# A change to a kernel

A Trainium2 kernel in Tile for eight cores. Each change is traced through the code before it is run; then its result is given, and at the end why.

## The inputs

From the reference program:

~~~python
kernel_name = 'mk_pixart_resid_d2_seqx_r8_2afe81'
~~~

The reference program's inputs, by name, type and shape, before any split over the cores:

~~~text
x: bfloat16 [2, 512, 128]
ctx_1024: bfloat16 [2, 77, 128]
condB_tau: bfloat16 [2]
fside_BxS2_0: bfloat16 [2, 77]
L0_xcond_Wq: bfloat16 [128, 128]
L0_xcond_bq: bfloat16 [128]
L0_xcond_Wk: bfloat16 [128, 128]
L0_xcond_bk: bfloat16 [128]
L0_xcond_Wv: bfloat16 [128, 128]
L0_xcond_bv: bfloat16 [128]
L0_xcond_Wo: bfloat16 [128, 128]
L0_xcond_bo: bfloat16 [128]
L0_ffn_gate_W: bfloat16 [8, 128]
L0_ffn_gate_b: bfloat16 [8]
L0_ffn_wi_W: bfloat16 [512, 128]
L0_ffn_wi_b: bfloat16 [512]
L0_ffn_wo_W: bfloat16 [128, 512]
L0_ffn_wo_b: bfloat16 [128]
L0_ffn_lora_A: bfloat16 [8, 4, 128]
L0_ffn_lora_B: bfloat16 [8, 512, 4]
L1_xcond_Wq: bfloat16 [128, 128]
L1_xcond_bq: bfloat16 [128]
L1_xcond_Wk: bfloat16 [128, 128]
L1_xcond_bk: bfloat16 [128]
L1_xcond_Wv: bfloat16 [128, 128]
L1_xcond_bv: bfloat16 [128]
L1_xcond_Wo: bfloat16 [128, 128]
L1_xcond_bo: bfloat16 [128]
L1_ffn_switch_w: bfloat16 [128, 8]
L1_ffn_switch_b: bfloat16 [8]
L1_ffn_w1: bfloat16 [8, 128, 512]
L1_ffn_b1: bfloat16 [8, 512]
L1_ffn_w2: bfloat16 [8, 512, 128]
L1_ffn_b2: bfloat16 [8, 128]
~~~

## The kernel

This version passes the check below.

~~~python
from contextlib import ExitStack
import ml_dtypes
import numpy as np
import concourse.bass as bass
from concourse import mybir
BF = mybir.dt.bfloat16
F32 = mybir.dt.float32
ACT = mybir.ActivationFunctionType
ALU = mybir.AluOpType
AX = mybir.AxisListType
H, SK, D, NE, F = 16, 77, 128, 8, 512
SP_ = 80
GROUPS = [(0, 480, 0, 6), (480, 400, 6, 5), (880, 400, 11, 5)]
CHUNKS = [(0, 1, 2), (3, 4, 5), (6, 7, 8, 9)]
C = 130
def input_shard_spec():
    return {
        "x": ("core_a", ("core_b", "hbm"), None),
        "ctx_1024": ("core_a", None, None),
        "condB_tau": ("core_a",),
        "fside_BxS2_0": ("core_a", None),
    }
def _constants():
    bf = ml_dtypes.bfloat16
    p = np.arange(128)
    col = np.arange(1280)
    head, key = col // SP_, col % SP_
    oh = ((p[:, None] - 1 == head[None, :]) & (key < SK)[None, :])
    bm = np.zeros((128, 10, 128), bool)
    for j in range(10):
        row = 128 * j + p
        bm[:, j, :] = (row[:, None] // SP_ == p[None, :] // 8) & (row % SP_ < SK)[:, None]
    c = np.zeros((128, C + 257), np.float32)
    c[:, 0:128] = np.eye(128) - 1.0 / 128
    c[:, 129] = 1.0 / 128
    c[:, C:C + 128] = oh[:, 384:512]
    c[:, C + 128:C + 256] = oh[:, 768:896]
    root = np.float32(np.sqrt(128e-5))
    c[0, C + 256] = np.float32(bf(root))
    c[1, C + 256] = root - c[0, C + 256]
    return oh.astype(bf), bm.reshape(128, 1280).astype(bf), c.astype(bf)
def kernel(tc, ins, outs):
    nc = tc.nc
    with ExitStack() as es:
        cp = es.enter_context(tc.sbuf_pool(name="const", bufs=1))
        pp = es.enter_context(tc.psum_pool(name="ps", bufs=1))
        with tc.manual_schedule():
            acc = body(tc, ins, cp, pp)
        every = cp.tile([64, 8, 2, D], BF, name="every")
        dst = outs[0][:, :, :].rearrange("b s d -> (b s) d").rearrange("(r h p b) d -> h p r (b d)", r=8, h=2, b=2)
        with tc.collective(replica_groups=[list(range(8))], shared_outs=[every[:]], sems=2) as cc:
            for h in range(2):
                cc.remote_dma_broadcast_einops(every[h * 32:(h + 1) * 32], acc[h * 64:(h + 1) * 64], remote_sem=cc.sems[h],
                                               repeat="R (p b) f -> S p R b f", sizes={"b": 2})
            for h in range(2):
                cc.wait_inc(cc.sems[h], 16, acquire=[every[h * 32:(h + 1) * 32]])
        for h in range(2):
            nc.sync.dma_start(out=dst[h], in_=every[h * 32:(h + 1) * 32].rearrange("p r b d -> p r (b d)"))
def body(tc, ins, cp, pp):
    nc = tc.nc
    V, A, P, T = nc.vector, nc.scalar, nc.gpsimd, nc.tensor
    def sb(shape, dt, n):
        return cp.tile(shape, dt, name=n)
    nb = [0]
    def bank(tag):
        nb[0] += 1
        return pp.tile([128, 512], F32, name=f"{tag}_{nb[0]}", tag=tag)
    def mm(o, l, r, start, stop):
        return T.matmul(o, l, r, start=start, stop=stop, skip_group_check=True)
    def dma(e, o, i):
        e.dma_start(out=o, in_=i)
    SPQ, ACQ, PQ = nc.sync, nc.scalar, nc.gpsimd
    oh_c, bm_c, c_c = (nc.inline_tensor(a, name=f"cst{i}") for i, a in enumerate(_constants()))
    W = {k: sb([128, D], BF, "n_" + k) for k in [f"L{i}_xcond_W{c}" for i in range(2) for c in "qkvo"]}
    x_b, ctx = sb([128, D], BF, "x_b"), sb([128, D], BF, "ctx")
    hm16, hmD, ohd = sb([128, H], BF, "hm16"), sb([128, 1280], BF, "hmD"), sb([128, 1280], BF, "ohd")
    bmD, cst = sb([128, 10, D], BF, "bmD"), sb([128, C + 257], BF, "cst")
    c0b, c1b = sb([128, 1], BF, "c0b"), sb([128, 6], BF, "c1b")
    rows = sb([128, 3, D], BF, "rows")
    ga, wi, wo = sb([128, D], BF, "ga"), sb([128, 4, D], BF, "wi"), sb([128, 128, 4], BF, "wo")
    bn, bn2 = sb([128, NE, 4, 4], BF, "bn"), sb([128, 4, NE, 4], BF, "bn2")
    bT = sb([128, 128, 4], BF, "bT")
    gbB, sbB = sb([128, 8], BF, "gbB"), sb([128, 8], BF, "sbB")
    b1 = sb([128, 128, 4], BF, "b1")
    b2z = sb([128, D], BF, "b2z")
    sw = sb([128, 8], BF, "sw")
    w1 = sb([128, NE, 128, 4], BF, "w1")
    w2 = sb([128, NE, 4, D], BF, "w2")
    ident = sb([128, 128], BF, "ident")
    ones_w = sb([128, 128], BF, "ones_w")
    zt = sb([128, 8, 128], BF, "zt")
    nm = [zt[:, g, :] for g in range(3)]
    msk, lt, gal, oh1, wd = (zt[:, g, :] for g in range(3, 8))
    cen = cst[:, 0:C]
    lA = sb([33, 128], BF, "lA")
    ctxT = sb([128, 3, SP_], BF, "ctxT")
    ks = [sb([128, SP_], BF, f"ks{i}") for i in range(2)]
    ones0 = ident[:, 0:1].broadcast_to([128, 128])
    ones_d = sb([128, 128], BF, "ones_d")
    col = lambda k: ins[k][:].unsqueeze(1)
    row = lambda k: ins[k][:].unsqueeze(0)
    flat = lambda t: t.rearrange("p f c -> p (f c)")
    row3 = ohd[0:1, :].rearrange("p (h s) -> p h s", h=H)
    wz = sb([128, 128], BF, "wz")
    V.memset(wz[:], 0.0)
    V.memset(ones_w[:], 1.0)
    V.memset(ctx[64:128, :], 0.0)
    V.memset(rows[:], 0.0)
    V.memset(ohd[:], 0.0)
    V.memset(zt[:].rearrange("p a b -> p (a b)"), 0.0)
    V.memset(ctxT[:], 0.0)
    eps = sb([128, 1], F32, "eps")
    V.memset(eps[:], 1e-5)
    for i in range(2):
        V.memset(ks[i][:, SK:], 0.0)
    for g in range(3):
        V.memset(nm[g][:, 0:1], 1.0)
    V.memset(msk[:, 32:33], 1.0)
    def spread(e, h0, hn):
        o = hmD[:, h0 * SP_:(h0 + hn) * SP_].rearrange("p (h s) -> p h s", s=SP_)
        i = hm16[:, h0:h0 + hn].unsqueeze(2).broadcast_to([128, hn, SP_])
        (e.copy if e is A else e.tensor_copy)(out=o, in_=i)
    A.preload_act_table_set("natural_log_exp_and_others")
    st, mv, rstd = sb([128, 6], F32, "st"), sb([128, 2], F32, "mv"), sb([128, 1], F32, "rstd0")
    lnv = sb([128, 1], F32, "lnv0")
    P.affine_select(out=ident[:], in_=ones_w[:], pattern=[[-1, 128]], compare_op=ALU.is_equal, fill=0.0, base=0, channel_multiplier=1)
    dma(PQ, c0b[:], ins["condB_tau"][:].unsqueeze(0).broadcast_to([128, 1]))
    dma(SPQ, x_b[:], ins["x"][0])
    V.bn_stats(out=st[:], in_=x_b[:])
    V.bn_aggr(out=mv[:], in_=st[:])
    dma(PQ, row3[:, :, 0:SK], ins["fside_BxS2_0"][:, :].unsqueeze(1).broadcast_to([1, H, SK]))
    P.affine_select(out=hm16[:], in_=ones_w[:, 0:H], pattern=[[-8, H]], compare_op=ALU.is_ge, fill=0.0, base=0, channel_multiplier=1)
    P.affine_select(out=hm16[:], in_=hm16[:], pattern=[[8, H]], compare_op=ALU.is_ge, fill=0.0, base=7, channel_multiplier=-1)
    A.activation(out=lnv[:], in_=mv[:, 1:2], func=ACT.Ln, bias=eps[:], scale=1.0)
    A.activation(out=rstd[:], in_=lnv[:], func=ACT.Exp, scale=-0.5)
    spread(P, 0, 6)
    spread(P, 6, 5)
    P.memset(ga[:], 0.0)
    dma(PQ, rows[0:1, 2, :], row("L1_xcond_bk"))
    dma(PQ, c1b[:, 0:1], col("L0_xcond_bo"))
    dma(PQ, c1b[:, 1:2], col("L0_xcond_bv"))
    P.memset(lA[32:33, :], 1.0)
    P.memset(wd[0:1, :], 1.0 / D)
    P.memset(ones_d[:], 1.0 / D)
    L = lambda k: dma(SPQ, W[k][:], ins[k][:, :])
    L("L0_xcond_Wk")
    dma(SPQ, ctx[0:SK, :], ins["ctx_1024"][0])
    L("L0_xcond_Wq")
    dma(SPQ, rows[0:1, 0, :], row("L0_xcond_bk"))
    dma(SPQ, rows[0:1, 1, :], row("L0_xcond_bq"))
    dma(SPQ, ohd[1:17, :], oh_c[1:17, :])
    L("L0_xcond_Wv")
    dma(SPQ, bmD[:].rearrange("p j d -> p (j d)"), bm_c[:, :])
    dma(SPQ, cst[:], c_c[:, :])
    L("L0_xcond_Wo")
    L("L1_xcond_Wk")
    dma(SPQ, wi[:], ins["L0_ffn_wi_W"][:, :].rearrange("(p c) d -> p c d", c=4))
    dma(SPQ, ga[0:32, :], ins["L0_ffn_lora_A"][:, :, :].rearrange("e r d -> (e r) d"))
    dma(SPQ, ga[32:40, :], ins["L0_ffn_gate_W"][:, :])
    L("L1_xcond_Wq")
    dma(SPQ, c1b[:, 3:4], col("L1_xcond_bq"))
    dma(SPQ, bn[:].rearrange("p e c r -> p e (c r)"), ins["L0_ffn_lora_B"][:, :, :].rearrange("e (p c) r -> p e (c r)", c=4))
    dma(SPQ, flat(wo[:]), ins["L0_ffn_wo_W"][:, :])
    dma(SPQ, gbB[:], ins["L0_ffn_gate_b"][:].unsqueeze(0).broadcast_to([128, 8]))
    P.memset(bT[:], 0.0)
    dma(SPQ, flat(bT[32:33]), ins["L0_ffn_wi_b"][:].unsqueeze(0))
    dma(SPQ, c1b[:, 2:3], col("L0_ffn_wo_b"))
    for k in ("Wv", "Wo"):
        L("L1_xcond_" + k)
    for i, k in enumerate(("L1_xcond_bv", "L1_xcond_bo")):
        dma(SPQ, c1b[:, 4 + i:5 + i], col(k))
    dma(SPQ, sw[:], ins["L1_ffn_switch_w"][:, :])
    dma(SPQ, sbB[:], ins["L1_ffn_switch_b"][:].unsqueeze(0).broadcast_to([128, 8]))
    def warm(b, n):
        for _ in range(n):
            mm(b[:, 0:128], wz[:], wz[:], True, True)
    class Attention:
        def __init__(self, i):
            self.i = i
            self.sc = [bank(f"sc{g}") for g in range(3)]
            self.pt = sb([128, 10, 128], BF, f"pt{i}")
            self.nmT = [sb([128, 128], BF, f"nmT{i}{g}") for g in range(3)]
        def bias(self, g):
            c0, cn, _, _ = GROUPS[g]
            mm(self.sc[g][:, 0:cn], ones0, ohd[:, c0:c0 + cn], True, False)
        def score(self, g, xT, km):
            c0, cn, _, _ = GROUPS[g]
            mm(self.sc[g][:, 0:cn], xT, km[:, c0:c0 + cn], self.i == 1, True)
        def top(self, g):
            c0, cn, h0, hn = GROUPS[g]
            V.tensor_reduce(out=nm[g][:, 1 + h0:1 + h0 + hn], in_=self.sc[g][:, 0:cn].rearrange("p (h s) -> p h s", s=SP_)[:, :, 0:SK],
                            axis=AX.X, op=ALU.max, negate=True)
        def st_begin(self):
            self.sct = [bank(f"st{g}") for g in range(3)]
        def st_main(self, g, xT, km):
            for n, j in enumerate(CHUNKS[g]):
                mm(self.sct[g][:, n * 128:(n + 1) * 128], km[:, j * 128:(j + 1) * 128], xT, n == 0, False)
        def nm_T(self, g, e):
            o = bank(f"sc{g}")[:, 0:128]
            mm(o, nm[g], ident[:], True, True)
            if e is A:
                A.copy(out=self.nmT[g][:], in_=o)
            else:
                V.tensor_copy(out=self.nmT[g][:], in_=o)
        def sub(self, g):
            for n, j in enumerate(CHUNKS[g]):
                o = self.sct[g][:, n * 128:(n + 1) * 128]
                if n == 0 and g > 0:
                    mm(o, cst[:, C + (g - 1) * 128:C + g * 128], self.nmT[g - 1][:], False, False)
                mm(o, ohd[:, j * 128:(j + 1) * 128], self.nmT[g][:], False, True)
        def exp(self, g):
            ch = CHUNKS[g]
            w = len(ch) * 128
            A.activation(out=self.pt[:, ch[0]:ch[-1] + 1, :].rearrange("p j t -> p (j t)"), in_=self.sct[g][:, 0:w],
                         func=ACT.Exp, scale=float(8.0 ** -0.5))
        def sums(self, g):
            if g == 0:
                self.sm = bank("sc0")
            for j in CHUNKS[g]:
                mm(self.sm[:, 0:128], bmD[:, j, :], self.pt[:, j, :], j == 0, j == 9)
        def av(self, g):
            if g == 0:
                self.os = bank("sc2")
            for j in CHUNKS[g]:
                mm(self.os[:, 0:128], vbd[self.i][:, j, :], self.pt[:, j, :], j == 0, j == 9)
        def bias_out(self, S, ST, bo, bv):
            self.S, self.ST = S, ST
            bo, bv = bo.broadcast_to([128, 128]), bv.broadcast_to([128, 128])
            mm(S, bo, cen, False, False)
            mm(S, bv, woT[self.i][:], False, False)
            mm(ST, cen[:, 0:128], bo, False, False)
            mm(ST, woT[self.i][:, 0:128], bv, False, False)
        def finish(self):
            i = self.i
            ls, at = sb([128, 128], F32, f"ls{i}"), sb([128, 128], BF, f"at{i}")
            A.activation(out=self.sm[:, 128:256], in_=self.sm[:, 0:128], func=ACT.Ln)
            A.activation(out=ls[:], in_=self.sm[:, 128:256], func=ACT.Exp, scale=-1.0)
            V.tensor_tensor(out=at[:], in0=self.os[:, 0:128], in1=ls[:], op=ALU.mult)
            mm(self.S, at[:], woT[i][:], False, True)
            mm(self.ST, woT[i][:, 0:128], at[:], False, True)
    wkT = [sb([128, D], BF, f"wkT{i}") for i in range(2)]
    wvT = [sb([128, D], BF, f"wvT{i}") for i in range(2)]
    woT = [sb([128, C], BF, f"woT{i}") for i in range(2)]
    kbd = [sb([128, 1280], BF, f"kbd{i}") for i in range(2)]
    vun = [sb([128, 5, D], BF, f"vun{i}") for i in range(2)]
    vbd = [sb([128, 10, D], BF, f"vbd{i}") for i in range(2)]
    wqT, tau = sb([128, D], BF, "wqT"), sb([128, 1], F32, "tau")
    ctxTf = ctxT[:].rearrange("p r s -> p (r s)")
    def tr(o, src, w=128, start=True):
        mm(o[:, 0:w], src, ident[:] if w == 128 else cen, start, True)
        return o[:, 0:w]
    def key(i, b):
        mm(b[:, 0:SK], wkT[i][:], ctxTf[:, 0:SK], i == 0, False)
        mm(b[:, 0:SK], rows[:, i * 2, :], ones_w[:, 0:SK], False, True)
        V.tensor_scalar(out=ks[i][:, 0:SK], in0=b[:, 0:SK], scalar1=tau[:], scalar2=None, op0=ALU.mult)
    def key_bd(i, e, h0, hn):
        e.tensor_tensor(out=kbd[i][:, h0 * SP_:(h0 + hn) * SP_].rearrange("p (h s) -> p h s", s=SP_),
                        in0=ks[i][:].unsqueeze(1).broadcast_to([128, hn, SP_]),
                        in1=hmD[:, h0 * SP_:(h0 + hn) * SP_].rearrange("p (h s) -> p h s", s=SP_), op=ALU.mult)
    def value(i, o, j, start):
        off = (128 * j) % SP_
        mm(o, ctxTf[:, off:off + 128], wvT[i][:], start, True)
    def v_mask(i, e, j0, n):
        e.tensor_tensor(out=vbd[i][:, j0:j0 + n, :], in0=vun[i][:, j0 % 5:j0 % 5 + n, :], in1=bmD[:, j0:j0 + n, :], op=ALU.mult)
    xn0, xn0T, xT, qT = sb([128, D], BF, "xn0"), sb([128, D], BF, "xn0T"), sb([128, D], BF, "xT"), sb([128, D], BF, "qT")
    wb = bank("st2")
    warm(wb, 20)
    b_wk = tr(bank("sc0"), W["L0_xcond_Wk"][:])
    V.tensor_copy(out=wkT[0][:], in_=b_wk)
    warm(wb, 2)
    b_ctx = tr(bank("sc1"), ctx[:])
    V.tensor_scalar(out=xn0[:], in0=x_b[:], scalar1=mv[:, 0:1], scalar2=rstd[:], op0=ALU.subtract, op1=ALU.mult)
    b_xT = tr(bank("x"), x_b[:])
    V.tensor_copy(out=xT[:], in_=b_xT)
    V.tensor_copy(out=tau[:], in_=c0b[:])
    A.copy(out=ctxT[:, 0, 0:SK], in_=b_ctx[:, 0:SK])
    spread(A, 11, 5)
    warm(wb, 2)
    b_wq = tr(bank("sc2"), W["L0_xcond_Wq"][:])
    key(0, bank("st0"))
    A.copy(out=wqT[:], in_=b_wq)
    b_xn = tr(bank("st1"), xn0[:])
    A.copy(out=xn0T[:], in_=b_xn)
    A.copy(out=ctxT[:, 1:3, 0:SK], in_=b_ctx[:, 0:SK].unsqueeze(1).broadcast_to([128, 2, SK]))
    warm(wb, 2)
    key_bd(0, V, 0, 6)
    b_q = bank("s")
    mm(b_q[:, 0:128], rows[:, 1, :], ones_w[:], True, False)
    mm(b_q[:, 0:128], wqT[:], xn0T[:], False, True)
    A.copy(out=qT[:], in_=b_q[:, 0:128])
    at0 = Attention(0)
    at0.bias(0)
    key_bd(0, V, 6, 5)
    key_bd(0, V, 11, 5)
    at0.score(0, qT[:], kbd[0])
    at0.top(0)
    b_wv = tr(bank("x"), W["L0_xcond_Wv"][:])
    A.copy(out=wvT[0][:], in_=b_wv)
    at0.bias(1)
    at0.score(1, qT[:], kbd[0])
    at0.top(1)
    bv = bank("st2")
    for j in range(4):
        value(0, bv[:, j * 128:(j + 1) * 128], j, j == 0)
    value(0, b_q[:, 128:256], 4, False)
    A.copy(out=vun[0][:, 0:4, :].rearrange("p j d -> p (j d)"), in_=bv[:, 0:512])
    at0.nm_T(0, A)
    A.copy(out=vun[0][:, 4, :], in_=b_q[:, 128:256])
    at0.bias(2)
    at0.score(2, qT[:], kbd[0])
    at0.top(2)
    at0.st_begin()
    at0.st_main(0, qT[:], kbd[0])
    v_mask(0, P, 5, 3)
    v_mask(0, P, 8, 2)
    at0.st_main(1, qT[:], kbd[0])
    at0.st_main(2, qT[:], kbd[0])
    at0.nm_T(1, A)
    at0.sub(0)
    at0.exp(0)
    b_w2 = bank("x")
    b_wo = tr(b_w2[:, 0:C], W["L0_xcond_Wo"][:], C)
    b_wk1 = tr(b_w2[:, 256:384], W["L1_xcond_Wk"][:], 128, False)
    at0.nm_T(2, V)
    at0.sub(1)
    at0.exp(1)
    V.tensor_copy(out=wkT[1][:], in_=b_wk1)
    v_mask(0, V, 0, 5)
    wiT, woc = sb([128, 4, 128], BF, "wiT"), sb([128, 4, C], BF, "woc")
    wq1, wsum, wu = sb([128, D], BF, "wq1"), sb([128, 1], F32, "wsum"), sb([128, 1], F32, "wu")
    at0.sub(2)
    at0.exp(2)
    mm(b_w2[:, 464:504], ga[:, :], ident[:, 0:40], False, True)
    key(1, b_w2[:, 384:512])
    V.tensor_copy(out=woT[0][:], in_=b_wo)
    V.tensor_copy(out=gal[:, 0:40], in_=b_w2[:, 464:504])
    P.tensor_copy(out=bn2[:], in_=bn[:].rearrange("p e c r -> p c e r"))
    for h0, hn in ((0, 6), (6, 5), (11, 5)):
        key_bd(1, P, h0, hn)
    at0.sums(0)
    at0.sums(1)
    at0.av(0)
    at0.av(1)
    at0.sums(2)
    at0.av(2)
    bw = bank("sc1")
    for c in range(4):
        mm(bw[:, c * 128:(c + 1) * 128], wi[:, c, :], ident[:], c == 0, c == 3)
    S, ST = bank("s")[:, 0:C], bank("x")[:, 0:128]
    mm(S, xT[:], cen, True, False)
    mm(S[:, 128:129], ones_w[:], cst[:, C + 256:C + 257], False, False)
    mm(ST, cen[:, 0:128], xT[:], True, False)
    at0.bias_out(S, ST, c1b[:, 0:1], c1b[:, 1:2])
    V.tensor_reduce(out=wsum[:], in_=W["L1_xcond_Wq"][:], axis=AX.X, op=ALU.add)
    V.tensor_scalar(out=wu[:], in0=c1b[:, 3:4], scalar1=wsum[:], scalar2=1.0 / D, op0=ALU.subtract, op1=ALU.mult)
    V.tensor_scalar(out=wq1[:], in0=W["L1_xcond_Wq"][:], scalar1=wu[:], scalar2=None, op0=ALU.add)
    at0.finish()
    bb = bank("st0")
    for c in range(4):
        mm(bb[0:32, c * 128:(c + 1) * 128], bn2[:, c].rearrange("p e r -> p (e r)"), ident[:], c == 0, c == 3)
    b_o = [bank("st2"), bank("sc1")]
    for c in range(4):
        b_ = b_o[0] if c < 3 else b_o[1]
        mm(b_[:, (c % 3) * C:(c % 3 + 1) * C], wo[:, :, c], cen, c % 3 == 0, c >= 2)
    A.copy(out=wiT[:].rearrange("p c d -> p (c d)"), in_=bw[:])
    def stats(n):
        sq, var = sb([128, 129], F32, "sq" + n), sb([128, 1], F32, "var" + n)
        l, r = sb([128, 1], F32, "lnv" + n), sb([128, 1], F32, "rstd" + n)
        A.activation(out=sq[:], in_=S[:, 0:129], func=ACT.Square, scale=float(128.0 ** -0.5), accum_out=var[:])
        A.activation(out=l[:], in_=var[:], func=ACT.Ln)
        A.activation(out=r[:], in_=l[:], func=ACT.Exp, scale=-0.5)
        return r
    xcT1, xcb1, xnT1, diag1 = (sb([128, D], BF, n) for n in ("xcT1", "xcb1", "xnT1", "diag1"))
    g1 = sb([128, 1280], BF, "g1")
    def g1_mm(g, b):
        c0, cn, _, _ = GROUPS[g]
        mm(b[:, 0:cn], wq1[:], kbd[1][:, c0:c0 + cn], True, False)
        mm(b[:, 0:cn], wd, ohd[:, c0:c0 + cn], False, True)
    def g1_evac(g, b, e):
        c0, cn, _, _ = GROUPS[g]
        (A.copy if e is A else e.tensor_copy)(out=g1[:, c0:c0 + cn], in_=b[:, 0:cn])
    rstd1 = stats("1")
    V.tensor_copy(out=xcT1[:], in_=ST)
    V.tensor_copy(out=xcb1[:], in_=S[:, 0:128])
    bgt, blo = bank("sc0"), bank("st1")
    mm(bgt[:, 0:8], xcT1[:], gal[:, 32:40], True, True)
    mm(blo[:, 0:128], gal, xcT1[:], True, True)
    bga = bank("sc2")
    g1_mm(0, bga)
    A.copy(out=lA[0:32, :], in_=blo[0:32, 0:128])
    lg0, mx0 = sb([128, 8], F32, "lg0"), sb([128, 1], F32, "mx0")
    V.scalar_tensor_tensor(out=lg0[:], in0=bgt[:, 0:8], scalar=rstd1[:], in1=gbB[:], op0=ALU.mult, op1=ALU.add)
    V.tensor_scalar(out=diag1[:], in0=ident[:], scalar1=rstd1[:], scalar2=None, op0=ALU.mult)
    V.tensor_reduce(out=mx0[:], in_=lg0[:], axis=AX.X, op=ALU.max)
    V.tensor_scalar(out=msk[:, 0:32].rearrange("p (e r) -> p e r", r=4), in0=lg0[:].unsqueeze(2).broadcast_to([128, 8, 4]),
                    scalar1=mx0[:], scalar2=rstd1[:], op0=ALU.is_ge, op1=ALU.mult)
    b_x1 = b_o[1][:, 256:384]
    mm(b_x1, xcb1[:], diag1[:], False, True)
    A.copy(out=bT[0:32].rearrange("p f c -> p c f"), in_=bb[0:32, :].rearrange("p (c f) -> p c f", c=4))
    A.copy(out=xnT1[:], in_=b_x1)
    mm(S, c1b[:, 2:3].broadcast_to([128, 128]), cen, False, False)
    mm(ST, cen[:, 0:128], c1b[:, 2:3].broadcast_to([128, 128]), False, False)
    A.copy(out=woc[:, 0:3, :].rearrange("p c d -> p (c d)"), in_=b_o[0][:, 0:3 * C])
    A.copy(out=woc[:, 3, :], in_=b_o[1][:, 0:C])
    b_m = tr(bank("sc0"), msk)
    h0 = [bank("st1"), bank("st0")]
    hb = lambda c: h0[c // 2][:, c % 2 * 128:(c % 2 + 1) * 128]
    for c in (2, 3, 0, 1):
        mm(hb(c), wiT[:, c, :], xnT1[:], c % 2 == 0, False)
    V.tensor_tensor(out=lt[0:33, :], in0=b_m[0:33, :], in1=lA[:], op=ALU.mult)
    b_wv = tr(bank("st2"), W["L1_xcond_Wv"][:])
    V.tensor_copy(out=wvT[1][:], in_=b_wv)
    for c in (2, 3, 0, 1):
        mm(hb(c), bT[:, :, c], lt, False, c % 2 == 1)
    hT = sb([128, 4, 128], BF, "hT")
    for e, b_ in ((V, 1), (A, 0)):
        o, i_ = hT[:, 2 * b_:2 * b_ + 2, :].rearrange("p c t -> p (c t)"), h0[b_][:, 0:256]
        e.tensor_relu(out=o, in_=i_) if e is V else e.activation(out=o, in_=i_, func=ACT.Relu)
    bgb, bgc = bank("sc0"), bank("sc1")
    g1_mm(1, bgb)
    g1_evac(0, bga, V)
    g1_evac(1, bgb, V)
    for g in range(3):
        V.memset(nm[g][:, 0:1], 0.0)
    for c in (2, 3, 0, 1):
        mm(S, hT[:, c, :], woc[:, c, :], False, c == 1)
    for c in (3, 0, 1, 2):
        mm(ST, woc[:, c, 0:128], hT[:, c, :], False, c == 2)
    g1_mm(2, bgc)
    xcb2, xn2T, diag2 = sb([128, D], BF, "xcb2"), sb([128, D], BF, "xn2T"), sb([128, D], BF, "diag2")
    rstd2 = stats("2")
    V.tensor_copy(out=xcb2[:], in_=S[:, 0:128])
    V.tensor_scalar(out=diag2[:], in0=ident[:], scalar1=rstd2[:], scalar2=None, op0=ALU.mult)
    bv, bv2 = bank("st2"), bank("st1")
    for j in range(4):
        value(1, bv[:, j * 128:(j + 1) * 128], j, j == 0)
    value(1, bv2[:, 256:384], 4, True)
    b_wo = tr(bv2, W["L1_xcond_Wo"][:], C, False)
    b_x2 = bank("st0")
    mm(b_x2[:, 0:128], ones_d[:], ones_w[:], True, False)
    mm(b_x2[:, 0:128], xcb2[:], diag2[:], False, True)
    A.copy(out=xn2T[:], in_=b_x2[:, 0:128])
    g1_evac(2, bgc, V)
    A.copy(out=vun[1][:, 0:4, :].rearrange("p j d -> p (j d)"), in_=bv[:])
    A.copy(out=vun[1][:, 4, :], in_=bv2[:, 256:384])
    A.copy(out=woT[1][:], in_=b_wo)
    P.memset(b1[:], 0.0)
    P.memset(b2z[:], 0.0)
    dma(SPQ, flat(b1[0:8]), ins["L1_ffn_b1"][:, :])
    dma(SPQ, b2z[0:8, :], ins["L1_ffn_b2"][:, :])
    dma(SPQ, w1[:].rearrange("p e f c -> p e (f c)"), ins["L1_ffn_w1"][:, :, :].rearrange("e d f -> d e f"))
    dma(SPQ, w2[:].rearrange("p e c d -> p e (c d)"), ins["L1_ffn_w2"][:, :, :].rearrange("e (p c) d -> p e (c d)", c=4))
    at1 = Attention(1)
    for g in range(3):
        at1.score(g, xn2T[:], g1)
        at1.top(g)
    at1.st_begin()
    v_mask(1, P, 0, 3)
    v_mask(1, P, 3, 2)
    v_mask(1, P, 5, 2)
    at1.st_main(0, xn2T[:], g1)
    at1.st_main(2, xn2T[:], g1)
    at1.st_main(1, xn2T[:], g1)
    at1.nm_T(0, A)
    at1.nm_T(1, A)
    at1.sub(0)
    at1.exp(0)
    at1.nm_T(2, V)
    at1.sub(1)
    at1.exp(1)
    v_mask(1, V, 7, 3)
    at1.bias_out(S, ST, c1b[:, 5:6], c1b[:, 4:5])
    at1.sub(2)
    at1.exp(2)
    for g in range(3):
        at1.sums(g)
        at1.av(g)
    wb = bank("st1")
    warm(wb, 8)
    at1.finish()
    xcb3, xcT3, xnT3 = sb([128, D], BF, "xcb3"), sb([128, D], BF, "xcT3"), sb([128, D], BF, "xnT3")
    diag3 = sb([128, D], BF, "diag3")
    rstd3 = stats("3")
    A.activation(out=diag3[:], in_=ident[:], func=ACT.Copy, scale=rstd3[:])
    V.tensor_copy(out=xcT3[:], in_=ST)
    V.tensor_copy(out=xcb3[:], in_=S[:, 0:128])
    warm(wb, 5)
    bl = bank("sc1")
    mm(bl[:, 0:8], xcT3[:], sw[:], True, True)
    warm(wb, 6)
    lg, nx = sb([128, 8], F32, "lg"), sb([128, 1], F32, "nx")
    V.scalar_tensor_tensor(out=lg[:], in0=bl[:, 0:8], scalar=rstd3[:], in1=sbB[:], op0=ALU.mult, op1=ALU.add)
    V.tensor_reduce(out=nx[:], in_=lg[:], axis=AX.X, op=ALU.max, negate=True)
    b_xn = bank("st0")
    mm(b_xn[:, 0:128], xcb3[:], diag3[:], True, True)
    V.tensor_scalar(out=oh1[:, 0:8], in0=lg[:], scalar1=nx[:], scalar2=0.0, op0=ALU.add, op1=ALU.is_ge)
    pe_, ps_, pr, ohf = sb([128, 8], F32, "pe_"), sb([128, 1], F32, "ps_"), sb([128, 1], F32, "pr"), sb([128, 8], F32, "ohf")
    A.copy(out=xnT3[:], in_=b_xn[:, 0:128])
    A.activation(out=pe_[:], in_=lg[:], func=ACT.Exp, bias=nx[:], accum_out=ps_[:])
    A.preload_act_table_set("gelu_apprx_tanh_and_others")
    P.tensor_scalar(out=ohf[:], in0=lg[:], scalar1=nx[:], scalar2=0.0, op0=ALU.add, op1=ALU.is_ge)
    xm, mbu = sb([128, NE, 128], BF, "xm"), sb([128, 6, 128], BF, "mbu")
    mb = [bank("sc0"), bank("st2"), bank("sc2")]
    place = {0: (0, 0), 1: (0, 1), 2: (1, 0), 3: (1, 1), 4: (1, 2), 5: (1, 3), 6: (2, 0), 7: (2, 1)}
    for e in range(NE):
        n, k = place[e]
        mm(mb[n][:, k * 128:(k + 1) * 128], oh1[:, e:e + 1].broadcast_to([128, 128]), ident[:], k == 0, e in (1, 5, 7))
    for e, w in ((0, 1), (1, 1), (2, 2), (4, 2), (6, 2)):
        n, k = place[e]
        V.tensor_tensor(out=xm[:, e:e + w, :], in0=mb[n][:, k * 128:(k + w) * 128].rearrange("p (e t) -> p e t", e=w),
                        in1=xnT3[:].unsqueeze(1).broadcast_to([128, w, 128]), op=ALU.mult)
    b_om = tr(bank("st0"), oh1)
    omT = sb([128, 128], BF, "omT")
    A.copy(out=omT[:], in_=b_om)
    A.copy(out=mbu[:, 0:2, :].rearrange("p e t -> p (e t)"), in_=mb[1][:, 0:256])
    A.copy(out=mbu[:, 2:4, :].rearrange("p e t -> p (e t)"), in_=mb[1][:, 256:512])
    A.copy(out=mbu[:, 4:6, :].rearrange("p e t -> p (e t)"), in_=mb[2][:, 0:256])
    hh = [bank("st1"), bank("sc1")]
    h2 = sb([128, 4, 128], BF, "h2")
    hk = sb([128, 6, 4, 128], BF, "hk")
    half = lambda c: hh[c // 2][:, c % 2 * 128:(c % 2 + 1) * 128]
    def w1_mm(e, c):
        mm(half(c), w1[:, e, :, c], xm[:, e, :], e == 0 and c % 2 == 0, False)
    mean3, x3 = sb([128, 1], F32, "mean3"), sb([128, D], F32, "x3")
    V.tensor_copy(out=mean3[:], in_=S[:, 129:130])
    V.tensor_scalar(out=x3[:], in0=S[:, 0:128], scalar1=mean3[:], scalar2=None, op0=ALU.add)
    V.reciprocal(out=pr[:], in_=ps_[:])
    for e in range(4):
        for c in range(4):
            w1_mm(e, c)
    for q in range(2):
        for e in range(4, NE):
            for c in (2 * q, 2 * q + 1):
                w1_mm(e, c)
        for c in (2 * q, 2 * q + 1):
            mm(half(c), b1[:, :, c], omT[:], False, c % 2 == 1)
        A.activation(out=h2[:, 2 * q:2 * q + 2, :].rearrange("p c t -> p (c t)"), in_=hh[q][:, 0:256], func=ACT.Gelu_apprx_tanh)
        for n in (0, 2, 4):
            V.tensor_tensor(out=hk[:, n:n + 2, 2 * q:2 * q + 2, :], in0=h2[:, 2 * q:2 * q + 2, :].unsqueeze(1).broadcast_to([128, 2, 2, 128]),
                            in1=mbu[:, n:n + 2, :].unsqueeze(2).broadcast_to([128, 2, 2, 128]), op=ALU.mult)
    yA, Z = bank("sc2"), bank("sc0")
    mm(Z[:, 0:128], omT[:], b2z[:], True, False)
    tz = [sb([128, D], BF, f"tz{n}") for n in range(2)]
    def picked(es, q):
        for e in es:
            for c in (2 * q, 2 * q + 1):
                mm(Z[:, 0:128], hk[:, e, c, :], w2[:, 2 + e, c, :], False, False)
    def ys(q):
        for c in (2 * q, 2 * q + 1):
            mm(yA[:, 0:256], h2[:, c, :], w2[:, 0:2, c, :], c == 0, c == 3)
    ys(0)
    picked((0, 1, 2, 3, 4, 5), 0)
    ys(1)
    for n in range(2):
        A.activation(out=tz[n][:], in_=yA[:, n * 128:(n + 1) * 128], func=ACT.Copy, scale=ohf[:, n:n + 1])
    picked((0, 1, 2, 3, 4, 5), 1)
    for n in range(2):
        mm(Z[:, 0:128], ident[:], tz[n][:], False, n == 1)
    acc = sb([128, D], BF, "acc")
    V.scalar_tensor_tensor(out=acc[:], in0=Z[:, 0:128], scalar=pr[:], in1=x3[:], op0=ALU.mult, op1=ALU.add)
    return acc
~~~

## The check

Each version is built for the chip and then run in the instruction-level simulator with its race detector on. The run must end, and the outputs must be finite and agree with the reference within bounds. A version can fail by a data race, a semaphore race, a deadlock, NaN or inf, wrong values, a read of memory that it has not written, or a refusal by the build. The simulator fills memory that was never written with NaN and refuses most reads of bytes that still belong to an earlier tile. Tile gives a tile its slot at its first write; tiles of one tag take their slots in the order in which the code first writes them, while other ready work may be reordered; a deadlock over slots is found when the kernel is built.

## Change 1, to the kernel above

~~~diff
--- before.py
+++ after.py
@@ -11,7 +11,7 @@
 H, SK, D, NE, F = 16, 77, 128, 8, 512
 SP_ = 80
 GROUPS = [(0, 480, 0, 6), (480, 400, 6, 5), (880, 400, 11, 5)]
-CHUNKS = [(0, 1, 2), (3, 4, 5), (6, 7, 8, 9)]
+CHUNKS = [(0, 1, 2), (3, 4, 5), (6, 7), (8, 9)]
 C = 130
 def input_shard_spec():
     return {
@@ -109,6 +109,7 @@
     V.memset(ohd[:], 0.0)
     V.memset(zt[:].rearrange("p a b -> p (a b)"), 0.0)
     V.memset(ctxT[:], 0.0)
+    V.memset(ga[:], 0.0)
     eps = sb([128, 1], F32, "eps")
     V.memset(eps[:], 1e-5)
     for i in range(2):
@@ -135,7 +136,6 @@
     A.activation(out=rstd[:], in_=lnv[:], func=ACT.Exp, scale=-0.5)
     spread(P, 0, 6)
     spread(P, 6, 5)
-    P.memset(ga[:], 0.0)
     dma(PQ, rows[0:1, 2, :], row("L1_xcond_bk"))
     dma(PQ, c1b[:, 0:1], col("L0_xcond_bo"))
     dma(PQ, c1b[:, 1:2], col("L0_xcond_bv"))
@@ -192,9 +192,11 @@
                             axis=AX.X, op=ALU.max, negate=True)
         def st_begin(self):
             self.sct = [bank(f"st{g}") for g in range(3)]
-        def st_main(self, g, xT, km):
-            for n, j in enumerate(CHUNKS[g]):
-                mm(self.sct[g][:, n * 128:(n + 1) * 128], km[:, j * 128:(j + 1) * 128], xT, n == 0, False)
+        def st_main(self, k, xT, km):
+            if k == 3:
+                self.sct.append(bank("sc1"))
+            for n, j in enumerate(CHUNKS[k]):
+                mm(self.sct[k][:, n * 128:(n + 1) * 128], km[:, j * 128:(j + 1) * 128], xT, n == 0, False)
         def nm_T(self, g, e):
             o = bank(f"sc{g}")[:, 0:128]
             mm(o, nm[g], ident[:], True, True)
@@ -202,26 +204,24 @@
                 A.copy(out=self.nmT[g][:], in_=o)
             else:
                 V.tensor_copy(out=self.nmT[g][:], in_=o)
-        def sub(self, g):
-            for n, j in enumerate(CHUNKS[g]):
-                o = self.sct[g][:, n * 128:(n + 1) * 128]
-                if n == 0 and g > 0:
-                    mm(o, cst[:, C + (g - 1) * 128:C + g * 128], self.nmT[g - 1][:], False, False)
-                mm(o, ohd[:, j * 128:(j + 1) * 128], self.nmT[g][:], False, True)
-        def exp(self, g):
-            ch = CHUNKS[g]
-            w = len(ch) * 128
-            A.activation(out=self.pt[:, ch[0]:ch[-1] + 1, :].rearrange("p j t -> p (j t)"), in_=self.sct[g][:, 0:w],
+        def cross(self, k):
+            mm(self.sct[k][:, 0:128], cst[:, C + (k - 1) * 128:C + k * 128], self.nmT[k - 1][:], False, False)
+        def sub(self, k):
+            for n, j in enumerate(CHUNKS[k]):
+                mm(self.sct[k][:, n * 128:(n + 1) * 128], ohd[:, j * 128:(j + 1) * 128], self.nmT[min(k, 2)][:], False, True)
+        def exp(self, k):
+            ch = CHUNKS[k]
+            A.activation(out=self.pt[:, ch[0]:ch[-1] + 1, :].rearrange("p j t -> p (j t)"), in_=self.sct[k][:, 0:len(ch) * 128],
                          func=ACT.Exp, scale=float(8.0 ** -0.5))
-        def sums(self, g):
-            if g == 0:
+        def sums(self, k):
+            if k == 0:
                 self.sm = bank("sc0")
-            for j in CHUNKS[g]:
+            for j in CHUNKS[k]:
                 mm(self.sm[:, 0:128], bmD[:, j, :], self.pt[:, j, :], j == 0, j == 9)
-        def av(self, g):
-            if g == 0:
+        def av(self, k):
+            if k == 0:
                 self.os = bank("sc2")
-            for j in CHUNKS[g]:
+            for j in CHUNKS[k]:
                 mm(self.os[:, 0:128], vbd[self.i][:, j, :], self.pt[:, j, :], j == 0, j == 9)
         def bias_out(self, S, ST, bo, bv):
             self.S, self.ST = S, ST
@@ -305,31 +305,36 @@
     value(0, b_q[:, 128:256], 4, False)
     A.copy(out=vun[0][:, 0:4, :].rearrange("p j d -> p (j d)"), in_=bv[:, 0:512])
     at0.nm_T(0, A)
-    A.copy(out=vun[0][:, 4, :], in_=b_q[:, 128:256])
     at0.bias(2)
     at0.score(2, qT[:], kbd[0])
     at0.top(2)
     at0.st_begin()
     at0.st_main(0, qT[:], kbd[0])
+    at0.nm_T(1, A)
     v_mask(0, P, 5, 3)
     v_mask(0, P, 8, 2)
+    A.copy(out=vun[0][:, 4, :], in_=b_q[:, 128:256])
     at0.st_main(1, qT[:], kbd[0])
-    at0.st_main(2, qT[:], kbd[0])
-    at0.nm_T(1, A)
+    b_w2 = bank("x")
+    b_wk1 = tr(b_w2[:, 256:384], W["L1_xcond_Wk"][:])
+    b_wo = tr(b_w2[:, 0:C], W["L0_xcond_Wo"][:], C, False)
+    V.tensor_copy(out=wkT[1][:], in_=b_wk1)
     at0.sub(0)
     at0.exp(0)
-    b_w2 = bank("x")
-    b_wo = tr(b_w2[:, 0:C], W["L0_xcond_Wo"][:], C)
-    b_wk1 = tr(b_w2[:, 256:384], W["L1_xcond_Wk"][:], 128, False)
-    at0.nm_T(2, V)
+    at0.cross(1)
     at0.sub(1)
     at0.exp(1)
-    V.tensor_copy(out=wkT[1][:], in_=b_wk1)
+    at0.nm_T(2, V)
+    at0.st_main(2, qT[:], kbd[0])
+    at0.cross(2)
+    at0.st_main(3, qT[:], kbd[0])
     v_mask(0, V, 0, 5)
     wiT, woc = sb([128, 4, 128], BF, "wiT"), sb([128, 4, C], BF, "woc")
     wq1, wsum, wu = sb([128, D], BF, "wq1"), sb([128, 1], F32, "wsum"), sb([128, 1], F32, "wu")
     at0.sub(2)
     at0.exp(2)
+    at0.sub(3)
+    at0.exp(3)
     mm(b_w2[:, 464:504], ga[:, :], ident[:, 0:40], False, True)
     key(1, b_w2[:, 384:512])
     V.tensor_copy(out=woT[0][:], in_=b_wo)
@@ -340,9 +345,11 @@
     at0.sums(0)
     at0.sums(1)
     at0.av(0)
+    at0.sums(2)
+    at0.sums(3)
     at0.av(1)
-    at0.sums(2)
     at0.av(2)
+    at0.av(3)
     bw = bank("sc1")
     for c in range(4):
         mm(bw[:, c * 128:(c + 1) * 128], wi[:, c, :], ident[:], c == 0, c == 3)
@@ -351,17 +358,18 @@
     mm(S[:, 128:129], ones_w[:], cst[:, C + 256:C + 257], False, False)
     mm(ST, cen[:, 0:128], xT[:], True, False)
     at0.bias_out(S, ST, c1b[:, 0:1], c1b[:, 1:2])
+    b_o = [bank("st2")]
+    for c in range(3):
+        mm(b_o[0][:, c * C:(c + 1) * C], wo[:, :, c], cen, c == 0, c == 2)
     V.tensor_reduce(out=wsum[:], in_=W["L1_xcond_Wq"][:], axis=AX.X, op=ALU.add)
     V.tensor_scalar(out=wu[:], in0=c1b[:, 3:4], scalar1=wsum[:], scalar2=1.0 / D, op0=ALU.subtract, op1=ALU.mult)
     V.tensor_scalar(out=wq1[:], in0=W["L1_xcond_Wq"][:], scalar1=wu[:], scalar2=None, op0=ALU.add)
     at0.finish()
+    b_o.append(bank("sc1"))
     bb = bank("st0")
     for c in range(4):
         mm(bb[0:32, c * 128:(c + 1) * 128], bn2[:, c].rearrange("p e r -> p (e r)"), ident[:], c == 0, c == 3)
-    b_o = [bank("st2"), bank("sc1")]
-    for c in range(4):
-        b_ = b_o[0] if c < 3 else b_o[1]
-        mm(b_[:, (c % 3) * C:(c % 3 + 1) * C], wo[:, :, c], cen, c % 3 == 0, c >= 2)
+    mm(b_o[1][:, 0:C], wo[:, :, 3], cen, True, True)
     A.copy(out=wiT[:].rearrange("p c d -> p (c d)"), in_=bw[:])
     def stats(n):
         sq, var = sb([128, 129], F32, "sq" + n), sb([128, 1], F32, "var" + n)
@@ -460,23 +468,33 @@
     v_mask(1, P, 5, 2)
     at1.st_main(0, xn2T[:], g1)
     at1.st_main(2, xn2T[:], g1)
+    at1.nm_T(0, A)
     at1.st_main(1, xn2T[:], g1)
-    at1.nm_T(0, A)
     at1.nm_T(1, A)
     at1.sub(0)
     at1.exp(0)
+    at1.cross(1)
     at1.nm_T(2, V)
     at1.sub(1)
     at1.exp(1)
     v_mask(1, V, 7, 3)
-    at1.bias_out(S, ST, c1b[:, 5:6], c1b[:, 4:5])
+    at1.st_main(3, xn2T[:], g1)
+    at1.cross(2)
     at1.sub(2)
     at1.exp(2)
-    for g in range(3):
-        at1.sums(g)
-        at1.av(g)
+    at1.sub(3)
+    at1.exp(3)
+    at1.sums(0)
+    at1.sums(1)
+    at1.av(0)
+    at1.sums(2)
+    at1.sums(3)
+    at1.av(1)
+    at1.av(2)
+    at1.av(3)
+    at1.bias_out(S, ST, c1b[:, 5:6], c1b[:, 4:5])
     wb = bank("st1")
-    warm(wb, 8)
+    warm(wb, 4)
     at1.finish()
     xcb3, xcT3, xnT3 = sb([128, D], BF, "xcb3"), sb([128, D], BF, "xcT3"), sb([128, D], BF, "xnT3")
     diag3 = sb([128, D], BF, "diag3")
@@ -536,7 +554,7 @@
             mm(half(c), b1[:, :, c], omT[:], False, c % 2 == 1)
         A.activation(out=h2[:, 2 * q:2 * q + 2, :].rearrange("p c t -> p (c t)"), in_=hh[q][:, 0:256], func=ACT.Gelu_apprx_tanh)
         for n in (0, 2, 4):
-            V.tensor_tensor(out=hk[:, n:n + 2, 2 * q:2 * q + 2, :], in0=h2[:, 2 * q:2 * q + 2, :].unsqueeze(1).broadcast_to([128, 2, 2, 128]),
+            (P if (n, q) == (4, 0) else V).tensor_tensor(out=hk[:, n:n + 2, 2 * q:2 * q + 2, :], in0=h2[:, 2 * q:2 * q + 2, :].unsqueeze(1).broadcast_to([128, 2, 2, 128]),
                             in1=mbu[:, n:n + 2, :].unsqueeze(2).broadcast_to([128, 2, 2, 128]), op=ALU.mult)
     yA, Z = bank("sc2"), bank("sc0")
     mm(Z[:, 0:128], omT[:], b2z[:], True, False)
@@ -549,13 +567,19 @@
         for c in (2 * q, 2 * q + 1):
             mm(yA[:, 0:256], h2[:, c, :], w2[:, 0:2, c, :], c == 0, c == 3)
     ys(0)
-    picked((0, 1, 2, 3, 4, 5), 0)
+    picked((0, 1), 0)
     ys(1)
     for n in range(2):
         A.activation(out=tz[n][:], in_=yA[:, n * 128:(n + 1) * 128], func=ACT.Copy, scale=ohf[:, n:n + 1])
-    picked((0, 1, 2, 3, 4, 5), 1)
+    picked((2, 3), 0)
+    picked((4, 5), 0)
+    picked((0, 1), 1)
+    picked((2, 3), 1)
     for n in range(2):
-        mm(Z[:, 0:128], ident[:], tz[n][:], False, n == 1)
+        mm(Z[:, 0:128], ident[:], tz[n][:], False, False)
+    for e in (4, 5):
+        for c in (2, 3):
+            mm(Z[:, 0:128], hk[:, e, c, :], w2[:, 2 + e, c, :], False, (e, c) == (5, 3))
     acc = sb([128, D], BF, "acc")
     V.scalar_tensor_tensor(out=acc[:], in0=Z[:, 0:128], scalar=pr[:], in1=x3[:], op0=ALU.mult, op1=ALU.add)
     return acc
~~~

### Trace

1. Hunks in order.
- `CHUNKS` becomes four entries, the last two `(6, 7)` and `(8, 9)`.
- The memset of `ga` moves from `P` to `V`, earlier in the code.
- `st_main(k)` takes a bank of tag `sc1` for k = 3.
- `sub` is split into `cross(k)` and `sub(k)`; `exp`, `sums`, `av` run over four chunks.
- Layer 0: `nm_T(1, A)` moves up; `A.copy(out=vun[0][:, 4, :]...)` moves down; `b_w2` (tag `x`) and its two transposes move up with their start flags swapped; `nm_T(2, V)`, `st_main(2)`, `st_main(3)` come after `exp(1)`.
- `sums`/`av` are reordered; three `wo` products into `st2` go before `at0.finish()`, the fourth into `sc1` after it.
- Layer 1: the same four-chunk order of `sums` and `av`, `bias_out` later, `warm(wb, 4)`.
- The tail: one `hk` product goes to `P`, `picked` is reordered, the `stop` flag moves.

2. Chunks against heads. Groups end at columns 480 and 880. Chunk 3 is columns 384 to 511 (heads 4, 5, 6), so it needs `nmT[0]` and `nmT[1]`: `cross(1)` uses `cst[:, C:C + 128]`, which is `oh[:, 384:512]`, and `sub(1)` uses `nmT[1]`. Chunk 6 is 768 to 895 and crosses 880: `cross(2)` uses `oh[:, 768:896]` with `nmT[1]`, and `sub(2)` uses `nmT[2]`. Chunks 8 and 9 are 1024 to 1279, heads 12 to 15, all in group 2; `min(3, 2)` = 2 is right. Row 0 of `oh` is zero, so `cross` does not add the bias a second time. The arithmetic holds.

3. Does the extra bank fit? Tags `sc0..2`, `st0..2`, `s`, `x` make eight banks of one buffer each, and no tag is new. On `sc1` the order of first writes in layer 0 is `b_ctx`, `at0.sc[1]`, `nm_T(1)`, `sct[3]`, `bw`, `b_o[1]`. `sct[3]` needs the `A.copy` of `nmT[1]`, coded well before it. `bw` needs `exp(3)`, also coded before `bw`. `b_o[1]` needs the copy of `bw` into `wiT`, coded just after that product; that copy on `A` depends only on the `bw` products and earlier `A` work, which needs nothing from `b_o[1]`. No cycle appears.

4. PSUM flags. In `b_w2` the first write is now `b_wk1` at columns 256:384 with start True. The Trainium skill's PSUM page states that such a matmul clears the bits of the whole bank over the quadrants written, and that a later one without the flag overwrites where the bit is clear. `b_wo` at 0:130 has start False and so overwrites, as do the `ga` transpose at 464:504 and `key(1)` at 384:461. Columns are disjoint. `sct[2]` and `sct[3]` each start with n == 0 True in their own bank, before `cross(2)` and `sub`. Closed.

5. `ga`: `V.memset(ga[:], 0.0)` is coded before both loads `ga[0:32, :]` and `ga[32:40, :]`, and the product reading all of `ga` comes later. Every row has a writer in order.

6. The moved copy of `vun[0][:, 4, :]`. The changed text reads, in order:
`at0.nm_T(1, A)`
`v_mask(0, P, 5, 3)`
`v_mask(0, P, 8, 2)`
`A.copy(out=vun[0][:, 4, :], in_=b_q[:, 128:256])`
Which slices do the two masks read? `v_mask` takes `in0=vun[i][:, j0 % 5:j0 % 5 + n, :]`.
- j0 = 5, n = 3: 5 % 5 = 0, slices 0, 1, 2. These come from `A.copy(out=vun[0][:, 0:4, :]...)`, coded earlier.
- j0 = 8, n = 2: 8 % 5 = 3, slices 3 and 4. Slice 3 is written; slice 4 is written only by the `A.copy` on the next line.
- j0 = 0, n = 5 on `V`: slices 0 to 4, coded after the copy.

7. Could slice 4 have another writer earlier? `vun` is made by `sb([128, 5, D], BF, f"vun{i}")` in a pool where each name is its own tile; no memset names it. The other writer, `A.copy(out=vun[0][:, 0:4, :]...)`, stops at slice 3, and the layer 1 copies write `vun[1]`. Before the change the copy of slice 4 stood right after `nm_T(0, A)`, ahead of both masks. So the move itself takes the producer behind a consumer.

8. Could scheduling rescue it? Dependencies follow code order: the read by `P` precedes the write by `A`, so the edge is write-after-read. `A` must hold its copy until the mask has read slice 4. Besides, `body` runs under `tc.manual_schedule()`. The read therefore meets 128 bf16 values per partition that nothing wrote, on every run. The simulator holds NaN there. `vbd[0][:, 9, :]` becomes NaN times the mask (a zero mask does not remove NaN), and `av(3)` with j = 9 would carry it into `os`, `at` and the outputs.

9. Layer 1 does not share this: `v_mask(1, P, 0, 3)`, `(3, 2)`, `(5, 2)` and `v_mask(1, V, 7, 3)` (slices 2, 3, 4) come after both copies into `vun[1]`. On `sc1`, `st_main(3)` follows `nm_T(1, A)`. `cross(2)` reads `nmT[1]`, already copied. `bias_out` accumulates into `S` and `ST` before `finish`, so the sum is unchanged.

10. The tail. `P.tensor_tensor` at n = 4, q = 0 reads `h2` and `mbu` and writes `hk`, all SBUF, so the rule that GpSimd cannot touch PSUM is kept. `picked((4, 5), 0)` is coded after it. The sums into `Z` cover e = 0..5 and c = 0..3 once each, plus `tz`; the closing `stop` falls on e = 5, c = 3. `tz` is written before its products. Nothing fails here.

11. Weighing. One certain fault stands: `v_mask(0, P, 8, 2)` reads `vun[0][:, 4, :]` before its only writer. It is met in layer 0 on every schedule. It should show as a read of memory never written; NaN further on is its consequence, so G ranks above E.

Verdict before the run: it reads memory that it has not written, or goes out of bounds (chance of passing: 3 in 100).

### Result

The version read memory that it had not written, or went out of bounds.

~~~text
concourse.bass_interp.WorkerFailure: Worker process crashed during simulation: 1 (exit code 1), 2 (exit code 1), 3 (exit code 1), 4 (exit code 1), 5 (exit code 1), 6 (exit code 1), 7 (exit code 1), 8 (exit code 1)
Worker 1 raised RuntimeError: Attempt to read data for sbuf tensor vun0_217 (id: 59) accessed memory that's partially uninitialized
(The other workers' errors are in this exception's `raised`, and on stderr.)
~~~

## Trying a fix

Step 6 found this fault: the message's tensor `vun0_217` is `vun[0]`, and "partially uninitialized" is its slice 4, read by `v_mask(0, P, 8, 2)` before the moved `A.copy`. The copy must precede that mask; it can still follow `nm_T(1, A)`, as the change wants.

~~~diff
--- before.py
+++ after.py
@@ -313,6 +313,6 @@
     at0.nm_T(1, A)
     v_mask(0, P, 5, 3)
+    A.copy(out=vun[0][:, 4, :], in_=b_q[:, 128:256])
     v_mask(0, P, 8, 2)
-    A.copy(out=vun[0][:, 4, :], in_=b_q[:, 128:256])
     at0.st_main(1, qT[:], kbd[0])
     b_w2 = bank("x")
~~~

With the copy ahead of the mask in code order, `P` waits for the write of slice 4, and the later mask on `V` also follows it. The copy needs only `b_q`, written by earlier products, so no cycle forms. No tile or bank is added. The remaining risk is a fault that the crash hid, in the reuse of `sc1` or in the tail; the recount of steps 3, 4 and 10 finds none. Chance of passing: 90 in 100.

The patched version passed the check.

The run confirms the cause: with the one hunk the version passes in the simulator; on a chip it was not run. The patch cures the fault and adds no more order than the data needs. It keeps the copy behind `at0.nm_T(1, A)` and gives up only its place behind both masks. The same copy could also stand ahead of the first mask.

## Why change 1 failed

A read takes its data from the writers coded before it: Tile derives dependencies from code order, so a copy coded after the mask becomes a write that waits for the read. The order comes from the code, and the refusal of unwritten memory from the check. Before the change the copy stood right after `at0.nm_T(0, A)`, ahead of both masks. On a chip, not run, slice 4 of the mask's input would be whatever SBUF held, so `vbd[0][:, 9, :]` and the attention of layer 0 could be wrong.

The trace in hindsight. The slice arithmetic in step 6 decided it, with step 7 ruling out another writer and step 8 setting the direction of the dependency; these hold. Step 8's NaN further on did not occur in this run, since the read itself was refused; step 11 had ranked it that way. Step 4 is wrong on one point of order: in layer 0 `at0.st_main(3, qT[:], kbd[0])` is coded after `at0.cross(2)`, so only `sct[2]` is started before it. This does no harm, because `cross(2)` writes `sct[2]` alone.

The results settle the doubt of steps 7 and 8, a hidden writer or a rescue by reordering. The patched version keeps the `sc1` order, the swapped flags in `b_w2` and the tail unchanged, so what steps 3, 4 and 10 concluded held in the simulator; on a chip, not run.

To carry over. When a change moves a copy that fills one slice of a tile, work out the slice indices of every read between its old and new place, modulo included, and check that each slice still has its writer earlier in the code; Tile does not move a producer ahead of a consumer coded before it.
